# A change to a kernel

A Trainium2 kernel in Tile for eight cores. Each change is traced through the code before it is run; then its result is given, and at the end why.

## The inputs

From the reference program:

~~~python
kernel_name = 'mk_macaron_d1_jaxref_r8_06abbe'
_drawn_inputs = setup_float32
def setup_float32(seed: int=0):
    np.random.seed(seed)
    _w = jnp.asarray
    def _L0_attn_setup():
        import jax, jax.numpy as jnp
        import numpy as np
        EMBED = 128
        HEADS = 16
        key = jax.random.key(0)
        ks = jax.random.split(key, 6)
        N, S = (1, 512)
        half = EMBED // 2
        x = jax.random.normal(ks[0], (N, S, EMBED), dtype=jnp.float32)
        Wq = jax.random.normal(ks[1], (half, half), dtype=jnp.float32) * 0.02
        Wk = jax.random.normal(ks[2], (half, half), dtype=jnp.float32) * 0.02
        Wv = jax.random.normal(ks[3], (half, half), dtype=jnp.float32) * 0.02
        Wo = jax.random.normal(ks[4], (EMBED, half), dtype=jnp.float32) * 0.02
        bo = jnp.zeros((EMBED,), dtype=jnp.float32)
        return {'x': x, 'Wq': Wq, 'Wk': Wk, 'Wv': Wv, 'Wo': Wo, 'bo': bo}
    _L0_attn_in = _L0_attn_setup()
    def _L0_ffn_setup():
        import jax, jax.numpy as jnp
        import numpy as np
        E, TOP_K, D, H = (8, 2, 128, 256)
        B, S = (2, 256)
        key = jax.random.key(0)
        ks = jax.random.split(key, 10)
        s = 0.02
        return {'x': jax.random.normal(ks[0], (B, S, D), dtype=jnp.float32), 'gate_w': jax.random.normal(ks[1], (E, D), dtype=jnp.float32) * s, 'gate_b': jnp.zeros((E,), dtype=jnp.float32), 'w0': jax.random.normal(ks[2], (E, H, D), dtype=jnp.float32) * s, 'b0': jnp.zeros((E, H), dtype=jnp.float32), 'w1': jax.random.normal(ks[3], (E, H, D), dtype=jnp.float32) * s, 'b1': jnp.zeros((E, H), dtype=jnp.float32), 'w2': jax.random.normal(ks[4], (E, D, H), dtype=jnp.float32) * s, 'b2': jnp.zeros((E, D), dtype=jnp.float32)}
    _L0_ffn_in = _L0_ffn_setup()
    _d = {'L0_attn_x': _L0_attn_in['x'], 'L0_attn_Wq': _L0_attn_in['Wq'], 'L0_attn_Wk': _L0_attn_in['Wk'], 'L0_attn_Wv': _L0_attn_in['Wv'], 'L0_attn_Wo': _L0_attn_in['Wo'], 'L0_attn_bo': _L0_attn_in['bo'], 'L0_ffn_gate_w': _L0_ffn_in['gate_w'], 'L0_ffn_gate_b': _L0_ffn_in['gate_b'], 'L0_ffn_w0': _L0_ffn_in['w0'], 'L0_ffn_b0': _L0_ffn_in['b0'], 'L0_ffn_w1': _L0_ffn_in['w1'], 'L0_ffn_b1': _L0_ffn_in['b1'], 'L0_ffn_w2': _L0_ffn_in['w2'], 'L0_ffn_b2': _L0_ffn_in['b2']}
    _x0 = _d['L0_attn_x']
    _d['L0_attn_x'] = jax.random.normal(jax.random.fold_in(jax.random.key(0), 1), (16, 256, 128), dtype=_x0.dtype)
    del _x0
    return _d
def setup_float32(seed=0):
    import zlib
    import numpy as np
    out = dict(_drawn_inputs(seed))
    spreads = {'L0_attn_bo': (0.0, 0.1),
     'L0_ffn_gate_b': (0.0, 0.1),
     'L0_ffn_b0': (0.0, 0.8),
     'L0_ffn_b1': (0.0, 0.8),
     'L0_ffn_b2': (0.0, 0.1)}
    factors = {'L0_attn_Wq': 8.0,
     'L0_attn_Wk': 8.0,
     'L0_attn_Wv': 8.0,
     'L0_attn_Wo': 8.0,
     'L0_ffn_w0': 8.0,
     'L0_ffn_w1': 8.0,
     'L0_ffn_w2': 7.903}
    for name, (base, spread) in spreads.items():
        noise = np.random.default_rng([zlib.crc32(name.encode()), seed]).standard_normal(out[name].shape)
        drawn = base * np.exp(spread * noise) if base else spread * noise
        out[name] = jnp.asarray(drawn.astype(out[name].dtype))
    for name, factor in factors.items():
        out[name] = (out[name] * factor).astype(out[name].dtype)
    return out
def setup_inputs():
    return {k: jnp.asarray(v).astype(jnp.bfloat16) for k, v in setup_float32(0).items()}
~~~

## The kernel

This version passes the check below. Lines that stand in the diff are not repeated here, as marked.

~~~python
import concourse.bass as bass
from concourse import mybir
from concourse.libnrt import PhysicalAddress
from concourse.replica_groups import get_dma_mask_from_physical, logical_to_physical_core_id
# ... lines 5 to 11 stand in the diff
P = 128
E = 8
# ... lines 14 to 19 stand in the diff
    outs = [o[:] for o in outs]
    V, A, G, T = nc.vector, nc.scalar, nc.gpsimd, nc.tensor
# ... lines 22 to 31 stand in the diff
        w1T = sb.tile([P, 1, 2048], BF, name="w1T")
        w0T = sb.tile([P, 1, 2048], BF, name="w0T")
        w2T = sb.tile([P, 2, 1024], BF, name="w2T")
# ... lines 35 to 44 stand in the diff
        wvn = sb.tile([64, 64], BF, name="wvn")
# ... lines 46 to 110 stand in the diff
            for a in range(2):
                V.bn_stats(out=bs[:, a], in_=xt[:, a])
            for a in range(2):
                V.bn_aggr(out=mv[:, a], in_=bs[:, a])
            ve = wk.tile([P, 2], F32, name="ve")
            V.tensor_scalar(out=ve[:], in0=mv[:, :, 1], scalar1=1e-5, scalar2=None, op0=ALU.add)
# ... lines 117 to 289 stand in the diff
            for arm in tc.SwitchCoreId([ET.Pool, ET.SP], n=128):
                me = arm.logical % 8
                base = arm.logical - me
                root = PhysicalAddress.from_phys(logical_to_physical_core_id(base))
                masks = [get_dma_mask_from_physical(logical_to_physical_core_id(base + r), root.phys) for r in range(8)]
                if me == 0:
                    cc.wait_entry_barrier(synchronizes=[gath[0][:], gath[1][:]])
                    for s in range(2):
                        cc.wait_inc(cc.sems[s], sum(bin(m).count("1") for m in masks[1:]), acquire=[gath[s][:]])
                        nc.sync.dma_start(out=ov[s, :, 0], in_=y[s][:].rearrange("p a d -> p (a d)"))
                        nc.sync.dma_start(out=ov[s, :, 1:8], in_=gath[s][:, 1:8])
                else:
                    for s in range(2):
                        cc.remote_dma(gath[s][:, me], y[s][:].rearrange("p a d -> p (a d)"), remote_sem=cc.sems[s],
                                      pid=root.pnc, routing_id=root.rid, dma_engine_mask=masks[me])
~~~

## The check

Each version is built for the chip and then run in the instruction-level simulator with its race detector on. The run must end, and the outputs must be finite and agree with the reference within bounds. A version can fail by a data race, a semaphore race, a deadlock, NaN or inf, wrong values, a read of memory that it has not written, or a refusal by the build. The simulator fills memory that was never written with NaN and refuses most reads of bytes that still belong to an earlier tile. Tile gives a tile its slot at its first write; tiles of one tag take their slots in the order in which the code first writes them, while other ready work may be reordered; a deadlock over slots is found when the kernel is built.

## Change 1, to the kernel above

~~~diff
--- before.py
+++ after.py
@@ -5,7 +5,6 @@
 AF = mybir.ActivationFunctionType
 ALU = mybir.AluOpType
 F32 = mybir.dt.float32
-F32R = mybir.dt.float32r
 BF = mybir.dt.bfloat16
 FH = mybir.dt.float16
 ET = mybir.EngineType
@@ -14,6 +13,25 @@
 GS = 1.0 / 256.0
 def input_shard_spec():
     return {"L0_attn_x": (("core_a", "core_b", "hbm"), None, None)}
+def drain(g):
+    for _ in g:
+        pass
+def merge(*gw):
+    live = [[g, w, 0.0] for g, w in gw]
+    while live:
+        for it in list(live):
+            it[2] += it[1]
+            while it[2] >= 1.0:
+                it[2] -= 1.0
+                try:
+                    next(it[0])
+                except StopIteration:
+                    live.remove(it)
+                    break
+        yield
+def chain(*gs):
+    for g in gs:
+        yield from g
 def kernel(tc, ins, outs):
     nc = tc.nc
     ins = {k: v[:] for k, v in ins.items()}
@@ -22,10 +40,17 @@
     from contextlib import ExitStack
     with ExitStack() as st:
         sb = st.enter_context(tc.sbuf_pool(name="sb", bufs=1))
-        wk = st.enter_context(tc.sbuf_pool(name="wk", bufs=3))
-        ps = st.enter_context(tc.psum_pool(name="ps", bufs=4))
-        psm = st.enter_context(tc.psum_pool(name="psm", bufs=2))
-        pacc = st.enter_context(tc.psum_pool(name="pacc", bufs=2))
+        wk = st.enter_context(tc.sbuf_pool(name="wk", bufs=4))
+        ps = st.enter_context(tc.psum_pool(name="ps", bufs=1))
+        st.enter_context(tc.manual_schedule(engines={ET.PE, ET.Activation, ET.DVE, ET.Pool, ET.SP}))
+        def pt1(name, shape=(P, 512), dt=F32):
+            return ps.tile(list(shape), dt, name=name, tag="h1", bufs=3)
+        def pt0(name, shape=(P, 512), dt=F32):
+            return ps.tile(list(shape), dt, name=name, tag="h0", bufs=2)
+        def ptm(name, shape=(P, 512), dt=F32):
+            return ps.tile(list(shape), dt, name=name, tag="sm", bufs=1)
+        def pta(name, shape):
+            return ps.tile(list(shape), F32, name=name, tag="acc", bufs=2)
         x0 = sb.tile([P, 2, 2, P], BF, name="x0")
         xs = ins["L0_attn_x"].rearrange("n (p a) d -> p n a d", a=2)
         nc.sync.dma_start(out=x0[:], in_=xs)
@@ -35,10 +60,10 @@
         w1r = ins["L0_ffn_w1"].rearrange("e h d -> (e h) d")
         w0r = ins["L0_ffn_w0"].rearrange("e h d -> (e h) d")
         w2r = ins["L0_ffn_w2"].rearrange("e d h -> (e d) h")
-        b0r = sb.tile([1, 2048], BF, name="b0r")
-        b1r = sb.tile([1, 2048], BF, name="b1r")
+        b1q = sb.tile([64, 4, 2, P], BF, name="b1q")
+        b0g = sb.tile([64, 256], BF, name="b0g")
         gwn = sb.tile([E, P], BF, name="gwn")
-        gbn = sb.tile([E, 1], BF, name="gbn")
+        gbn = sb.tile([1, E], BF, name="gbn")
         b2n = sb.tile([E, P], BF, name="b2n")
         wqn = sb.tile([64, 64], BF, name="wqn")
         wkn = sb.tile([64, 64], BF, name="wkn")
@@ -46,65 +71,59 @@
         won = sb.tile([P, 64], BF, name="won")
         bor = sb.tile([1, P], BF, name="bor")
         A.dma_start(out=gwn[:], in_=ins["L0_ffn_gate_w"])
-        A.dma_start(out=gbn[:], in_=ins["L0_ffn_gate_b"].rearrange("(e o) -> e o", o=1))
-        A.dma_start(out=b1r[:], in_=ins["L0_ffn_b1"].rearrange("e h -> (e h)").rearrange("(o n) -> o n", o=1))
+        A.dma_start(out=gbn[:], in_=ins["L0_ffn_gate_b"].rearrange("(o e) -> o e", o=1))
+        b1v = ins["L0_ffn_b1"].rearrange("(k r) h -> r k h", r=2)
+        for r in range(2):
+            A.dma_start(out=b1q[32 * r:32 * r + 1].rearrange("p k a c -> p k (a c)"), in_=b1v[r:r + 1])
         nc.sync.dma_start_transpose(out=w1T[:, :, 0:1024], in_=w1r[0:1024])
-        A.dma_start(out=b0r[:], in_=ins["L0_ffn_b0"].rearrange("e h -> (e h)").rearrange("(o n) -> o n", o=1))
         nc.sync.dma_start_transpose(out=w0T[:, :, 0:1024], in_=w0r[0:1024])
         nc.sync.dma_start_transpose(out=w1T[:, :, 1024:2048], in_=w1r[1024:2048])
         nc.sync.dma_start_transpose(out=w0T[:, :, 1024:2048], in_=w0r[1024:2048])
         nc.sync.dma_start_transpose(out=w2T[:], in_=w2r)
+        warm = sb.tile([P, 1], F32, name="warm")
+        V.memset(warm[:], 0.0)
+        idf = sb.tile([P, P], F32, name="idf")
+        V.memset(idf[:], 0.0)
+        A.activation(warm[:], warm[:], AF.Silu)
+        G.affine_select(out=idf[:], in_=idf[:], pattern=[[-1, P]], compare_op=ALU.not_equal,
+                        fill=1.0, base=0, channel_multiplier=1)
+        b0gz = V.memset(b0g[:], 0.0)
+        for r in range(2):
+            A.dma_start(out=b0g[32 * r:32 * r + E], in_=ins["L0_ffn_b0"])
         A.dma_start(out=b2n[:], in_=ins["L0_ffn_b2"])
         A.dma_start(out=wqn[:], in_=ins["L0_attn_Wq"])
         A.dma_start(out=wkn[:], in_=ins["L0_attn_Wk"])
         A.dma_start(out=wvn[:], in_=ins["L0_attn_Wv"])
         A.dma_start(out=won[:], in_=ins["L0_attn_Wo"])
         A.dma_start(out=bor[:], in_=ins["L0_attn_bo"].rearrange("(o n) -> o n", o=1))
-        idf = sb.tile([P, P], F32, name="idf")
-        V.memset(idf[:], 0.0)
-        G.affine_select(out=idf[:], in_=idf[:], pattern=[[-1, P]], compare_op=ALU.not_equal,
-                        fill=1.0, base=0, channel_multiplier=1)
-        idr = sb.tile([P, P], F32R, name="idr")
-        V.tensor_copy(out=idr[:], in_=idf[:])
+        nhalf = sb.tile([P, 2], F32, name="nhalf")
+        G.memset(nhalf[:], -0.5)
+        one1 = sb.tile([64, 256], BF, name="one1")
+        V.memset(one1[:], 1.0)
+        onef = sb.tile([1, P], F32, name="onef")
+        V.memset(onef[:], 1.0)
+        gx = [sb.tile([P, 2, P], FH, name=f"gx{s}") for s in range(2)]
+        for s in range(2):
+            V.memset(gx[s][:], 0.0)
         idh = sb.tile([P, P], FH, name="idh")
-        V.tensor_copy(out=idh[:], in_=idf[:])
         idb = sb.tile([P, P], BF, name="idb")
-        V.tensor_copy(out=idb[:], in_=idf[:])
-        cen = sb.tile([P, P], BF, name="cen")
-        V.tensor_scalar(out=cen[:], in0=idf[:], scalar1=-1.0 / P, scalar2=None, op0=ALU.add)
-        onr = sb.tile([1, P], BF, name="onr")
-        V.memset(onr[:], 1.0 / P)
-        one1 = sb.tile([1, P], BF, name="one1")
-        V.memset(one1[:], 1.0)
-        nhalf = sb.tile([P, 2], F32, name="nhalf")
-        V.memset(nhalf[:], -0.5)
-        sel = sb.tile([E, E, P], F32R, name="sel")
-        V.tensor_copy(out=sel[:], in_=idf[0:E, 0:E].unsqueeze(2).to_broadcast([E, E, P]))
-        gsum = sb.tile([E, 1], F32, name="gsum")
-        V.tensor_reduce(out=gsum[:], in_=gwn[:], axis=mybir.AxisListType.X, op=ALU.add)
-        gadj = sb.tile([E, 1], F32, name="gadj")
-        V.tensor_tensor(out=gadj[:], in0=gbn[:], in1=gsum[:], op=ALU.subtract)
-        V.tensor_scalar(out=gadj[:], in0=gadj[:], scalar1=1.0 / P, scalar2=None, op0=ALU.mult)
-        gwc = sb.tile([E, P], F32, name="gwc")
-        V.tensor_scalar(out=gwc[:], in0=gwn[:], scalar1=gadj[:, 0:1], scalar2=None, op0=ALU.add)
-        pg = psm.tile([P, 512], F32, name="pg", tag="sm")
-        T.matmul(pg[:, 0:E], lhsT=gwc[:], rhs=idf[0:E, 0:E], start=True, stop=True)
+        gbf = sb.tile([1, E], F32, name="gbf")
         gwT = sb.tile([P, E], F32, name="gwT")
-        V.tensor_copy(out=gwT[:], in_=pg[:, 0:E])
-        b2p = sb.tile([E, P], F32R, name="b2p")
-        G.tensor_copy(out=b2p[:], in_=b2n[:])
-        w1p = sb.tile([P, 2048], F32R, name="w1p")
-        w0p = sb.tile([P, 2048], F32R, name="w0p")
-        def prep(c):
-            cs = slice(512 * c, 512 * c + 512)
-            p1 = ps.tile([P, 512], F32, name="p1", tag="mm")
-            T.matmul(p1[:], lhsT=cen[:], rhs=w1T[:, 0, cs], start=True, stop=False)
-            T.matmul(p1[:], lhsT=onr[:], rhs=b1r[:, cs], start=False, stop=True)
-            A.copy(out=w1p[:, cs], in_=p1[:])
-            p0 = ps.tile([P, 512], F32, name="p0", tag="mm")
-            T.matmul(p0[:], lhsT=cen[:], rhs=w0T[:, 0, cs], start=True, stop=False)
-            T.matmul(p0[:], lhsT=onr[:], rhs=b0r[:, cs], start=False, stop=True)
-            V.tensor_copy(out=w0p[:, cs], in_=p0[:])
+        mk = sb.tile([64, 4], F32, name="mk")
+        selq = sb.tile([64, 4, P], FH, name="selq")
+        b0q = sb.tile([64, 4, 256], BF, name="b0q")
+        def consts():
+            V.tensor_copy(out=idb[:], in_=idf[:])
+            V.tensor_copy(out=idh[:], in_=idf[:])
+            V.tensor_copy(out=gbf[:], in_=gbn[:])
+            V.tensor_tensor(out=mk[:], in0=idf[0:64, 0:8:2], in1=idf[0:64, 33:41:2], op=ALU.add)
+            pg = ptm("pg", (P, 512), BF)
+            T.transpose(pg[:, 0:E], gwn[:], idb[0:E, 0:E])
+            V.tensor_copy(out=gwT[:], in_=pg[:, 0:E])
+        def consts2():
+            G.tensor_copy(out=selq[:], in_=mk[:].unsqueeze(2).to_broadcast([64, 4, P]))
+            G.tensor_tensor(out=b0q[:], in0=b0g[:].unsqueeze(1).to_broadcast([64, 4, 256]),
+                            in1=mk[:].unsqueeze(2).to_broadcast([64, 4, 256]), op=ALU.mult)
         def stats(xt):
             bs = wk.tile([P, 2, 6], F32, name="bs")
             mv = wk.tile([P, 2, 2], F32, name="mv")
@@ -117,173 +136,253 @@
             rs = wk.tile([P, 2], F32, name="rs")
             G.tensor_tensor(out=rs[:], in0=ve[:], in1=nhalf[:], op=ALU.pow)
             return mv, rs
-        def ffn(xt, yt, first, s):
-            mv, rs = stats(xt)
-            mb = wk.tile([P, 2], F32, name="mb")
-            V.tensor_tensor(out=mb[:], in0=mv[:, :, 0], in1=rs[:], op=ALU.mult)
-            V.tensor_scalar(out=mb[:], in0=mb[:], scalar1=-1.0, scalar2=1.0, op0=ALU.mult, op1=ALU.add)
-            xa = wk.tile([P, 2, P], F32, name="xa")
-            for a in range(2):
-                V.tensor_scalar(out=xa[:, a], in0=xt[:, a], scalar1=rs[:, a:a + 1], scalar2=mb[:, a:a + 1],
-                                op0=ALU.mult, op1=ALU.add)
-            px = psm.tile([P, 512], F32, name="px", tag="sm")
-            for a in range(2):
-                T.matmul(px[:, 128 * a:128 * a + 128], lhsT=xa[:, a], rhs=idf[:], start=True, stop=True)
-            xaT = wk.tile([P, 256], F32R, name="xaT")
-            V.tensor_copy(out=xaT[:], in_=px[:, 0:256])
-            xaF = wk.tile([P, 256], F32, name="xaF")
-            A.copy(out=xaF[:], in_=px[:, 0:256])
-            pl = psm.tile([P, 512], F32, name="pl", tag="sm")
-            for a in range(2):
-                T.matmul(pl[:, 8 * a:8 * a + 8], lhsT=xaF[:, 128 * a:128 * a + 128], rhs=gwT[:], start=True, stop=True)
-            lg = wk.tile([P, 2, E], F32, name="lg")
-            V.tensor_copy(out=lg[:], in_=pl[:, 0:16].rearrange("p (a e) -> p a e", a=2))
-            m8 = wk.tile([P, 2, 8], F32, name="m8")
-            for a in range(2):
-                V.max(out=m8[:, a], in_=lg[:, a])
-            dl = wk.tile([P, 2], F32, name="dl")
-            V.tensor_tensor(out=dl[:], in0=m8[:, :, 0], in1=m8[:, :, 1], op=ALU.subtract)
-            th = wk.tile([P, 2], F32, name="th")
-            A.activation(th[:], dl[:], AF.Tanh, scale=0.5)
-            t1 = wk.tile([P, 2], F32, name="t1")
-            t2 = wk.tile([P, 2], F32, name="t2")
-            V.tensor_scalar(out=t1[:], in0=th[:], scalar1=0.5 * GS, scalar2=None, op0=ALU.mult)
-            V.tensor_scalar(out=t2[:], in0=th[:], scalar1=-0.25 * GS, scalar2=0.25 * GS, op0=ALU.mult, op1=ALU.add)
-            g = wk.tile([P, 2, E], F32R, name="g")
-            ga = wk.tile([P, 2, E], F32, name="ga")
-            for a in range(2):
-                V.tensor_scalar(out=ga[:, a], in0=lg[:, a], scalar1=m8[:, a, 1:2], scalar2=t2[:, a:a + 1],
-                                op0=ALU.is_ge, op1=ALU.mult)
-            gb_ = wk.tile([P, 2, E], F32, name="gb_")
-            for a in range(2):
-                V.tensor_scalar(out=gb_[:, a], in0=lg[:, a], scalar1=m8[:, a, 1:2], scalar2=t1[:, a:a + 1],
-                                op0=ALU.is_gt, op1=ALU.mult)
-            V.tensor_tensor(out=g[:], in0=ga[:], in1=gb_[:], op=ALU.add)
-            pt = psm.tile([P, 512], F32, name="pt", tag="sm")
-            for a in range(2):
-                T.matmul(pt[0:E, 128 * a:128 * a + 128], lhsT=g[:, a], rhs=idr[:], start=True, stop=True)
-            gT = wk.tile([E, 256], F32R, name="gT")
-            V.tensor_copy(out=gT[:], in_=pt[0:E, 0:256])
-            acc = pacc.tile([P, 2, P], F32, name="acc", tag="acc")
-            for a in range(2):
-                T.matmul(acc[:, a], lhsT=gT[:, 128 * a:128 * a + 128], rhs=b2p[:], start=(a == 0), stop=False,
-                         skip_group_check=True)
-            xg = wk.tile([P, E, 256], F32R, name="xg", bufs=2)
-            for e2 in range(4):
-                if first and s == 0:
-                    prep(e2)
-                sils = []
-                for e in (2 * e2, 2 * e2 + 1):
-                    h1 = ps.tile([P, 2, 256], F32, name="h1", tag="mm")
+        class Ffn:
+            def __init__(self, xt, yt, s, modes):
+                self.xt, self.yt, self.s, self.modes = xt, yt, s, modes
+                self.sil = {}
+            def pre(self):
+                xt, s = self.xt, self.s
+                mv, rs = stats(xt)
+                yield
+                xh = wk.tile([P, 2, P], F32, name="xh")
+                for a in range(2):
+                    V.tensor_scalar(out=xh[:, a], in0=xt[:, a], scalar1=mv[:, a, 0:1], scalar2=rs[:, a:a + 1],
+                                    op0=ALU.subtract, op1=ALU.mult)
+                yield
+                px = ptm("px")
+                for a in range(2):
+                    T.matmul(px[:, 128 * a:128 * a + 128], lhsT=xh[:, a], rhs=idf[:], start=True, stop=True)
+                self.xhT = wk.tile([P, 256], FH, name="xhT")
+                V.tensor_copy(out=self.xhT[:], in_=px[:, 0:256])
+                xhF = wk.tile([P, 256], F32, name="xhF")
+                A.copy(out=xhF[:], in_=px[:, 0:256])
+                yield
+                pl = ptm("pl")
+                for a in range(2):
+                    T.matmul(pl[:, 8 * a:8 * a + 8], lhsT=xhF[:, 128 * a:128 * a + 128], rhs=gwT[:], start=True,
+                             stop=False)
+                    T.matmul(pl[:, 8 * a:8 * a + 8], lhsT=onef[:], rhs=gbf[:], start=False, stop=True)
+                lg = pl[:, 0:16].rearrange("p (a e) -> p a e", a=2)
+                yield
+                m8 = wk.tile([P, 2, 8], F32, name="m8")
+                for a in range(2):
+                    V.max(out=m8[:, a], in_=lg[:, a])
+                ms = wk.tile([P, 2], F32, name="ms")
+                for a in range(2):
+                    V.tensor_scalar(out=ms[:, a:a + 1], in0=m8[:, a, 0:1], scalar1=m8[:, a, 1:2], scalar2=-0.5,
+                                    op0=ALU.add, op1=ALU.mult)
+                th = wk.tile([P, 2, E], F32, name="th")
+                for a in range(2):
+                    A.activation(th[:, a], lg[:, a], AF.Tanh, bias=ms[:, a:a + 1])
+                mq = wk.tile([P, 2, E], F32, name="mq")
+                for a in range(2):
+                    V.tensor_scalar(out=mq[:, a], in0=lg[:, a], scalar1=m8[:, a, 1:2], scalar2=0.25 * GS,
+                                    op0=ALU.is_ge, op1=ALU.mult)
+                yield
+                for r in range(2):
+                    V.scalar_tensor_tensor(out=gx[s][:, :, 32 * r:32 * r + E], in0=th[:], scalar=1.0, in1=mq[:],
+                                           op0=ALU.add, op1=ALU.mult)
+                pt = ptm("pt", (P, 1024), FH)
+                for a in range(2):
+                    T.transpose(pt[:, 128 * a:128 * a + 128], gx[s][:, a], idh[:])
+                self.gT = wk.tile([64, 256], FH, name="gT")
+                V.tensor_copy(out=self.gT[:], in_=pt[0:64, 0:256])
+                yield
+            def h1(self):
+                for k in range(4):
+                    hs = [pt1("h1", (P, 2, 256)) for _ in range(2)]
                     for hh in range(2):
-                        T.matmul(h1[:, hh], lhsT=w1p[:, 256 * e + 128 * hh:256 * e + 128 * hh + 128], rhs=xaT[:],
-                                 start=True, stop=True)
-                    sl = wk.tile([P, 2, 256], F32, name="sl", bufs=6)
-                    A.activation(sl[:], h1[:], AF.Silu)
-                    sils.append(sl)
-                gbc = ps.tile([P, 2, 256], F32, name="gbc", tag="mm")
-                for k in range(2):
-                    T.matmul(gbc[:, k], lhsT=sel[:, 2 * e2 + k], rhs=gT[:], start=True, stop=True)
-                V.tensor_tensor(out=xg[:, 2 * e2:2 * e2 + 2], in0=gbc[:],
-                                in1=xaT[:].unsqueeze(1).to_broadcast([P, 2, 256]), op=ALU.mult)
-                for k in range(2):
-                    e = 2 * e2 + k
-                    h0 = ps.tile([P, 2, 256], F32, name="h0", tag="mm")
-                    for hh in range(2):
-                        T.matmul(h0[:, hh], lhsT=w0p[:, 256 * e + 128 * hh:256 * e + 128 * hh + 128], rhs=xg[:, e],
-                                 start=True, stop=True)
-                    ac = wk.tile([P, 2, 256], FH, name="ac", bufs=4)
-                    V.tensor_tensor(out=ac[:], in0=h0[:], in1=sils[k][:], op=ALU.mult)
+                        for r in range(2):
+                            T.matmul(hs[r][:, hh], lhsT=b1q[32 * r:32 * r + 1, k, hh], rhs=one1[32 * r:32 * r + 1],
+                                     start=(hh == 0), stop=False, tile_position=(32 * r, 0), skip_group_check=True)
+                    for r in range(2):
+                        e = 2 * k + r
+                        for hh in range(2):
+                            c = 256 * e + 128 * hh
+                            T.matmul(hs[r][:, hh], lhsT=w1T[:, 0, c:c + 128], rhs=self.xhT[:], start=False, stop=True,
+                                     skip_group_check=True)
+                        sl = wk.tile([P, 2, 256], F32, name="sl", bufs=17)
+                        A.activation(sl[:], hs[r][:], AF.Silu)
+                        self.sil[e] = sl
+                        yield
+            def gate(self, k):
+                gb = pt0("gb", (P, 2, 256))
+                for r in range(2):
+                    T.matmul(gb[:, r], lhsT=selq[32 * r:32 * r + E, k], rhs=self.gT[32 * r:32 * r + E],
+                             start=True, stop=True, tile_position=(32 * r, 0))
+                self.xg[k] = wk.tile([P, 2, 256], FH, name="xg", bufs=8)
+                xb = self.xhT[:].unsqueeze(1).to_broadcast([P, 2, 256])
+                if self.modes[k] == "D":
+                    V.tensor_tensor(out=self.xg[k][:], in0=gb[:], in1=xb, op=ALU.mult)
+                else:
+                    gs = wk.tile([P, 2, 256], FH, name="gs", bufs=4)
+                    A.copy(out=gs[:], in_=gb[:])
+                    (G if self.modes[k] == "P" else V).tensor_tensor(out=self.xg[k][:], in0=gs[:], in1=xb, op=ALU.mult)
+            def w2(self, k):
+                for r in range(2):
+                    e = 2 * k + r
                     for hh in range(2):
                         for a in range(2):
-                            T.matmul(acc[:, a], lhsT=ac[:, hh, 128 * a:128 * a + 128],
+                            T.matmul(self.acc[:, a], lhsT=self.act[e][:, hh, 128 * a:128 * a + 128],
                                      rhs=w2T[:, hh, 128 * e:128 * e + 128], start=False,
                                      stop=(e == E - 1 and hh == 1), skip_group_check=True)
-            V.scalar_tensor_tensor(out=yt[:], in0=acc[:], scalar=1.0 / GS, in1=xt[:], op0=ALU.mult, op1=ALU.add)
-        x1 = sb.tile([P, 2, 2, P], F32, name="x1")
-        x2 = sb.tile([P, 2, 2, P], F32, name="x2")
-        y = [sb.tile([P, 2, P], BF, name=f"y{s}") for s in range(2)]
-        for s in range(2):
-            ffn(x0[:, s], x1[:, s], True, s)
+            def rest(self):
+                self.xg, self.act = {}, {}
+                self.gate(0)
+                yield
+                self.gate(1)
+                yield
+                self.acc = pta("acc", (P, 2, P))
+                for a in range(2):
+                    T.matmul(self.acc[:, a], lhsT=self.gT[0:E, 128 * a:128 * a + 128], rhs=b2n[:], start=(a == 0),
+                             stop=False, skip_group_check=True)
+                for k in range(4):
+                    hs = [pt0("h0", (P, 2, 256)) for _ in range(2)]
+                    for hh in range(2):
+                        for r in range(2):
+                            T.matmul(hs[r][:, hh], lhsT=b0q[32 * r:32 * r + E, k, 128 * hh:128 * hh + 128],
+                                     rhs=self.gT[32 * r:32 * r + E], start=(hh == 0), stop=False,
+                                     tile_position=(32 * r, 0), skip_group_check=True)
+                    for r in range(2):
+                        e = 2 * k + r
+                        for hh in range(2):
+                            c = 256 * e + 128 * hh
+                            T.matmul(hs[r][:, hh], lhsT=w0T[:, 0, c:c + 128], rhs=self.xg[k][:, r], start=False,
+                                     stop=True, skip_group_check=True)
+                        ac = wk.tile([P, 2, 256], FH, name="ac", bufs=6)
+                        V.tensor_tensor(out=ac[:], in0=hs[r][:], in1=self.sil[e][:], op=ALU.mult)
+                        self.act[e] = ac
+                        yield
+                    if k < 2:
+                        self.gate(k + 2)
+                        yield
+                    if k > 0:
+                        self.w2(k - 1)
+                self.w2(3)
+                yield
+                V.scalar_tensor_tensor(out=self.yt, in0=self.acc[:], scalar=1.0 / GS, in1=self.xt, op0=ALU.mult,
+                                       op1=ALU.add)
+                yield
         wqp = sb.tile([64, 4, 4, 32], BF, name="wqp")
         wkp = sb.tile([64, 4, 4, 32], BF, name="wkp")
         wvT = sb.tile([64, 64], BF, name="wvT")
         woT = sb.tile([64, P], BF, name="woT")
-        G.memset(wqp[:], 0.0)
-        G.memset(wkp[:], 0.0)
-        for src, dst in ((wqn, wqp), (wkn, wkp)):
-            pw = psm.tile([P, 512], BF, name="pw", tag="sm")
-            T.transpose(pw[0:64, 0:64], src[:], idb[0:64, 0:64])
-            V.tensor_copy(out=dst[:, :, :, 0:4], in_=pw[0:64, 0:64].rearrange("p (j i d) -> p j i d", j=4, i=4))
-        pw = psm.tile([P, 512], BF, name="pw", tag="sm")
-        T.transpose(pw[0:64, 0:64], wvn[:], idb[0:64, 0:64])
-        V.tensor_copy(out=wvT[:], in_=pw[0:64, 0:64])
-        pw = psm.tile([P, 512], BF, name="pw", tag="sm")
-        T.transpose(pw[0:64, 0:P], won[:], idb[:])
-        V.tensor_copy(out=woT[:], in_=pw[0:64, 0:P])
         v1 = [sb.tile([P, 2, 16, 5], FH, name=f"v1_{s}") for s in range(2)]
-        for s in range(2):
-            G.memset(v1[s][:], 1.0)
-        def attn(xt, yt, s):
-            mv, rs = stats(xt)
-            xh = wk.tile([P, 2, 64], FH, name="xh")
-            for a in range(2):
-                V.tensor_scalar(out=xh[:, a], in0=xt[:, a, 0:64], scalar1=mv[:, a, 0:1], scalar2=rs[:, a:a + 1],
-                                op0=ALU.subtract, op1=ALU.mult)
-            pL = psm.tile([P, 512], FH, name="pL", tag="sm")
-            for a in range(2):
-                T.transpose(pL[0:64, 128 * a:128 * a + 128], xh[:, a], idh[:])
-            LT = wk.tile([64, 256], FH, name="LT")
-            V.tensor_copy(out=LT[:], in_=pL[0:64, 0:256])
-            qT = wk.tile([P, 4, 256], FH, name="qT", bufs=2)
-            kT = wk.tile([P, 4, 256], FH, name="kT", bufs=2)
-            for wsrc, dst in ((wkp, kT), (wqp, qT)):
+        def attn_w():
+            G.memset(wqp[:], 0.0)
+            G.memset(wkp[:], 0.0)
+            for s in range(2):
+                G.memset(v1[s][:], 1.0)
+            pw = ptm("pw", (64, 1024), BF)
+            T.transpose(pw[:, 0:64], wqn[:], idb[0:64, 0:64])
+            T.transpose(pw[:, 64:128], wkn[:], idb[0:64, 0:64])
+            T.transpose(pw[:, 128:192], wvn[:], idb[0:64, 0:64])
+            T.transpose(pw[:, 192:320], won[:], idb[:])
+            yield
+            V.tensor_copy(out=wqp[:, :, :, 0:4], in_=pw[:, 0:64].rearrange("p (j i d) -> p j i d", j=4, i=4))
+            V.tensor_copy(out=wkp[:, :, :, 0:4], in_=pw[:, 64:128].rearrange("p (j i d) -> p j i d", j=4, i=4))
+            yield
+            A.copy(out=wvT[:], in_=pw[:, 128:192])
+            A.copy(out=woT[:], in_=pw[:, 192:320])
+            yield
+        class Attn:
+            def __init__(self, xt, yt, s):
+                self.xt, self.yt, self.s = xt, yt, s
+            def pre(self):
+                xt, s = self.xt, self.s
+                mv, rs = stats(xt)
+                yield
+                xh = wk.tile([P, 2, 64], FH, name="xl")
+                for a in range(2):
+                    V.tensor_scalar(out=xh[:, a], in0=xt[:, a, 0:64], scalar1=mv[:, a, 0:1], scalar2=rs[:, a:a + 1],
+                                    op0=ALU.subtract, op1=ALU.mult)
+                yield
+                pL = ptm("pL", (64, 1024), FH)
+                for a in range(2):
+                    T.transpose(pL[:, 128 * a:128 * a + 128], xh[:, a], idh[:])
+                LT = wk.tile([64, 256], FH, name="LT")
+                V.tensor_copy(out=LT[:], in_=pL[:, 0:256])
+                yield
+                self.qT = wk.tile([P, 4, 256], FH, name="qT", bufs=2)
+                self.kT = wk.tile([P, 4, 256], FH, name="kT", bufs=2)
                 for j2 in range(2):
-                    pq = ps.tile([P, 2, 256], F32, name="pq", tag="mm")
-                    for k in range(2):
-                        T.matmul(pq[:, k], lhsT=wsrc[:, 2 * j2 + k].rearrange("p i d -> p (i d)"), rhs=LT[:],
-                                 start=True, stop=True)
-                    V.tensor_copy(out=dst[:, 2 * j2:2 * j2 + 2], in_=pq[:])
-            pv = psm.tile([P, 512], F32, name="pv", tag="sm")
-            for a in range(2):
-                T.matmul(pv[:, 64 * a:64 * a + 64], lhsT=LT[:, 128 * a:128 * a + 128], rhs=wvT[:], start=True, stop=True)
-            V.tensor_copy(out=v1[s][:, :, :, 0:4], in_=pv[:, 0:128].rearrange("p (a h d) -> p a h d", a=2, h=16))
-            av = pacc.tile([P, 2, 16, 5], F32, name="av", tag="acc")
-            for j in range(4):
-                pts = []
-                for i in range(4):
-                    en = ps.tile([P, 2, 256], F32, name="en", tag="mm")
+                    for wsrc, dst, eng in ((wkp, self.kT, V.tensor_copy), (wqp, self.qT, A.copy)):
+                        pq = pt0("pq", (P, 2, 256))
+                        for k in range(2):
+                            T.matmul(pq[:, k], lhsT=wsrc[:, 2 * j2 + k].rearrange("p i d -> p (i d)"), rhs=LT[:],
+                                     start=True, stop=True)
+                        eng(out=dst[:, 2 * j2:2 * j2 + 2], in_=pq[:])
+                        yield
+                    if j2 == 0:
+                        pv = ptm("pv")
+                        for a in range(2):
+                            T.matmul(pv[:, 64 * a:64 * a + 64], lhsT=LT[:, 128 * a:128 * a + 128], rhs=wvT[:],
+                                     start=True, stop=True)
+                        V.tensor_copy(out=v1[s][:, :, :, 0:4],
+                                      in_=pv[:, 0:128].rearrange("p (a h d) -> p a h d", a=2, h=16))
+                        yield
+            def av(self, h):
+                for qt in range(2):
                     for kt in range(2):
-                        T.matmul(en[:, kt], lhsT=kT[32 * i:32 * i + 32, j, 128 * kt:128 * kt + 128],
-                                 rhs=qT[32 * i:32 * i + 32, j], start=True, stop=True, tile_position=(32 * i, 0))
-                    pe = wk.tile([P, 2, 256], BF, name="pe", bufs=6)
-                    A.activation(pe[:], en[:], AF.Exp, scale=float(8.0 ** -0.5))
-                    pts.append(pe)
-                for i in range(4):
-                    h = 4 * j + i
-                    for qt in range(2):
-                        for kt in range(2):
-                            T.matmul(av[:, qt, h], lhsT=pts[i][:, kt, 128 * qt:128 * qt + 128], rhs=v1[s][:, kt, h],
-                                     start=(kt == 0), stop=(kt == 1))
-            rc = wk.tile([P, 2, 16], F32, name="rc")
-            V.reciprocal(out=rc[:], in_=av[:, :, :, 4])
-            on = wk.tile([P, 2, 16, 4], FH, name="on")
-            V.tensor_tensor(out=on[:], in0=av[:, :, :, 0:4], in1=rc[:].unsqueeze(3).to_broadcast([P, 2, 16, 4]),
-                            op=ALU.mult)
-            po = psm.tile([P, 512], FH, name="po", tag="sm")
-            for a in range(2):
-                T.transpose(po[0:64, 128 * a:128 * a + 128], on[:, a].rearrange("p h d -> p (h d)"), idh[:])
-            oT = wk.tile([64, 256], FH, name="oT")
-            V.tensor_copy(out=oT[:], in_=po[0:64, 0:256])
-            pz = psm.tile([P, 512], F32, name="pz", tag="sm")
-            for a in range(2):
-                T.matmul(pz[:, 128 * a:128 * a + 128], lhsT=oT[:, 128 * a:128 * a + 128], rhs=woT[:], start=True, stop=False)
-                T.matmul(pz[:, 128 * a:128 * a + 128], lhsT=one1[:], rhs=bor[:], start=False, stop=True)
-            V.tensor_tensor(out=yt[:], in0=pz[:, 0:256].rearrange("p (a d) -> p a d", a=2), in1=xt[:], op=ALU.add)
-        for s in range(2):
-            attn(x1[:, s], x2[:, s], s)
-        for s in range(2):
-            ffn(x2[:, s], y[s][:], False, s)
+                        T.matmul(self.avp[:, qt, h], lhsT=self.pe[h][:, kt, 128 * qt:128 * qt + 128],
+                                 rhs=v1[self.s][:, kt, h], start=(kt == 0), stop=(kt == 1))
+            def main(self):
+                self.avp = pta("av", (P, 2, 16, 5))
+                self.pe = {}
+                for h in range(16):
+                    j, i = divmod(h, 4)
+                    en = pt1("en", (P, 2, 256))
+                    for kt in range(2):
+                        T.matmul(en[:, kt], lhsT=self.kT[32 * i:32 * i + 32, j, 128 * kt:128 * kt + 128],
+                                 rhs=self.qT[32 * i:32 * i + 32, j], start=True, stop=True, tile_position=(32 * i, 0))
+                    self.pe[h] = wk.tile([P, 2, 256], BF, name="pe", bufs=6)
+                    A.activation(self.pe[h][:], en[:], AF.Exp, scale=float(8.0 ** -0.5))
+                    if h >= 2:
+                        self.av(h - 2)
+                    yield
+                self.av(14)
+                self.av(15)
+                yield
+            def post(self):
+                avp = self.avp
+                rc = wk.tile([P, 2, 16], F32, name="rc")
+                V.reciprocal(out=rc[:], in_=avp[:, :, :, 4])
+                on = wk.tile([P, 2, 16, 4], FH, name="on")
+                V.tensor_tensor(out=on[:], in0=avp[:, :, :, 0:4], in1=rc[:].unsqueeze(3).to_broadcast([P, 2, 16, 4]),
+                                op=ALU.mult)
+                yield
+                po = ptm("po", (64, 1024), FH)
+                for a in range(2):
+                    T.transpose(po[:, 128 * a:128 * a + 128], on[:, a].rearrange("p h d -> p (h d)"), idh[:])
+                oT = wk.tile([64, 256], FH, name="oT")
+                V.tensor_copy(out=oT[:], in_=po[:, 0:256])
+                yield
+                pz = ptm("pz")
+                for a in range(2):
+                    T.matmul(pz[:, 128 * a:128 * a + 128], lhsT=oT[:, 128 * a:128 * a + 128], rhs=woT[:], start=True,
+                             stop=False)
+                    T.matmul(pz[:, 128 * a:128 * a + 128], lhsT=one1[0:1, 0:P], rhs=bor[:], start=False, stop=True)
+                V.tensor_tensor(out=self.yt, in0=pz[:, 0:256].rearrange("p (a d) -> p a d", a=2), in1=self.xt,
+                                op=ALU.add)
+                yield
+        x1 = sb.tile([P, 2, 2, P], F32, name="x1")
+        x2 = sb.tile([P, 2, 2, P], F32, name="x2")
+        y = [sb.tile([P, 2, P], BF, name=f"y{s}") for s in range(2)]
+        FA, FB = Ffn(x0[:, 0], x1[:, 0], 0, "DDDD"), Ffn(x0[:, 1], x1[:, 1], 1, "PPPP")
+        TA, TB = Attn(x1[:, 0], x2[:, 0], 0), Attn(x1[:, 1], x2[:, 1], 1)
+        HA, HB = Ffn(x2[:, 0], y[0][:], 0, "DDDD"), Ffn(x2[:, 1], y[1][:], 1, "PPPP")
+        pa = FA.pre()
+        next(pa)
+        consts()
+        drain(pa)
+        consts2()
+        drain(merge((chain(FA.h1(), FB.h1()), 1.0), (FA.rest(), 1.0), (chain(FB.pre(), attn_w()), 1.0)))
+        drain(merge((FB.rest(), 1.0), (TA.pre(), 1.0)))
+        drain(merge((TA.main(), 1.0), (TB.pre(), 0.7)))
+        drain(merge((TB.main(), 1.0), (chain(TA.post(), HA.pre()), 0.7)))
+        drain(chain(TB.post()))
+        drain(merge((chain(HA.h1(), HB.h1()), 1.0), (HA.rest(), 1.0), (HB.pre(), 1.0)))
+        drain(HB.rest())
         gath = [sb.tile([P, 8, 256], BF, name=f"gath{s}") for s in range(2)]
         ov = outs[0].rearrange("(r s) (p a) d -> s p r (a d)", s=2, a=2)
         with tc.collective(replica_groups=[list(range(8))], shared_outs=[gath[0][:], gath[1][:]], sems=2) as cc:
~~~

### Trace

1. The hunks in order.
- Helpers: `F32R` goes, and `drain`, `merge` and `chain` are added.
- Pools: `wk` bufs=4. One PSUM pool with tags h1 (3), h0 (2), sm (1), acc (2). `manual_schedule` over five engines.
- Loads: `b1q`, `b0g` and `gbn` as a row.
- Constants: `gx`, `mk`, `selq`, `b0q`, `one1`, `onef`, `consts`, `consts2`.
- `ffn` becomes class `Ffn` with `pre`, `h1`, `gate`, `w2`, `rest`, using fp16 and raw weights.
- `attn` becomes `attn_w` and class `Attn`. The driver merges generators. The collective is unchanged.

2. PSUM space. Each tile is at most 2 KiB per partition: (P,512) F32 is 2048 B, (P,2,256) F32 is 2048 B, (P,1024) FH is 2048 B, and `av` is 2·16·5·4 = 640 B, padded to a bank. Slots are 3+2+1+2 = 8, exactly eight banks.

3. Does the single sm slot deadlock? In `pre`, `px` is read by V and A before `pl` is written; `pl` is read by `V.max`, Tanh and `mq` before `pt`. In each merge only one stream uses sm: `chain(FB.pre(), attn_w())`, `TA.pre`, `TB.pre`, `chain(TA.post(), HA.pre())`, `HB.pre`. `pg` is consumed in `consts()` before `px`. Every release precedes the next first write in program order, so no cycle forms.

4. Does h0, with two slots, deadlock when `FB.rest` meets `TA.pre`? At k=0 the bias matmuls take both slots. After r=0, V reads `hs[0]`, then yields. `TA.pre` then writes one `pq`, takes the freed slot, and copies it out before its own yield. After r=1, `hs[1]` is free too. For k=1 and k=3 the order repeats. The reads always precede reuse in code order, so this closes.

5. Other rotations. `sl` has 17 slots for FA's 8 and FB's 8; HA reuses FA's after `ac` read them. `pe` with 6: `pe[6]` needs `av(0)`, issued at h=2. `ac` with 6: at most four live before `w2(k-1)`. acc: the third tile, `av` of TA, reuses FA's accumulator, already read into x1. `self.xhT` of FB is set on the third trip of its `pre`, and `FB.h1` starts on trip 9. `sil[0]` is written on h1's first trip, while `rest` reads it on its third.

6. Who writes the new constants? `mk[:,k]` adds `idf` columns 2k and 33+2k: rows 2k and 32+(2k+1) get 1.0. So `selq[32r:32r+8,k]` picks expert 2k+r. `b0q` masks `b0g`, zeroed and then loaded at rows 0–7 and 32–39. `b1q` rows 0 and 32 hold experts 2k and 2k+1, matching `one1` rows 0 and 32. `gx` is zeroed, then filled at columns 0–7 and 32–39, so `gT` carries the gates at both row groups. Every byte read has a writer.

7. Are the values right? With ms = −(m1+m2)/2, Tanh gives ±tanh((m1−m2)/2) for the top two, and 0.25·GS·(1+th) is the old `ga+gb_` sum. Removing `cen` while using `xh` without +1 and adding b1 and gates×b0 directly gives the same algebra. fp16 gates near 0.001 keep normal precision. Operand mixes of bf16 with fp16 occurred already in `acc` and `av`. Nothing suggests wrong values.

8. Written bits in `hs`. For hh=0 the bias has start=True, clearing the bank; for hh=1 it has start=False and overwrites on clear bits; the weight matmuls then add. Under the Trainium skill's PSUM page, `first_mm` clears the whole bank over the quadrants written, so the order serves. Row group 0 writes `hs[0]` and row group 1 writes `hs[1]`: two tiles, two banks.

9. Is the same separation kept in `gate`? The lines are `gb = pt0("gb", (P, 2, 256))` and, for r in 0..1, `T.matmul(gb[:, r], lhsT=selq[32 * r:32 * r + E, k], rhs=self.gT[32 * r:32 * r + E], start=True, stop=True, tile_position=(32 * r, 0))`. `gb` is 2048 B, one bank. r=0 runs on row tile (0,0), writing bytes 0–1023. r=1 runs on row tile (32,0), writing bytes 1024–2047 of the same bank on all 128 partitions, so all four quadrants are shared.

10. Does something order the two? They are back to back on TensorE with no semaphore between. The TensorE page states that matmuls to distinct row groups run concurrently, starting about 4 ns apart, while N=256 streams for over 100 ns. Completion in issue order does not stop the overlap. The PSUM page states that different row tiles may not access one bank at once, that software must synchronise them, and that two such writes in one bank × quadrant raise the collision. Disjoint columns do not help. Automatic dependencies give two TensorE instructions only queue order. Nothing in `gate` closes it.

11. Is it reached, and how often? `FA.rest` calls `gate(0)` on its first trip, so the first FFN meets it. It recurs for k=0..3 in FA, FB, HA and HB: 16 pairs. The old gate broadcast used `sel[:, 2 * e2 + k]` over one row group at partition 0 for both halves, so this pairing is new. `en` uses row tiles too, but each head has its own bank and both kt halves use the same row tile.

12. Remaining places. GpSimd operands (`gs`, `xhT`, `mk`, `b0g`, `ve`) are all SBUF. Each VectorE instruction has at most one PSUM tensor. `pq` and `pv` use K=64 from partition 0, with no row split. `acc`'s first K=8 matmul starts at partition 0 and the later ones use the full array, which includes that row group.

13. Weighing. Slots, values and coverage close. The one open point is `gb`: two concurrent row tiles writing one PSUM bank, on every schedule, from the first gate. The forecast is a PSUM bank conflict reported as a data race, with the remaining doubt being whether the detector follows pairs within TensorE.

Verdict before the run: it fails with a data race (chance of passing: 23 in 100).

### Result

The version failed with a data race.

~~~text
concourse.bass_interp.WorkerRaceCondition: Worker process crashed during simulation: 1 (exit code 1), 2 (exit code 1), 3 (exit code 1), 4 (exit code 1), 5 (exit code 1), 6 (exit code 1), 7 (exit code 1), 8 (exit code 1)
Worker 1 raised bass_rust.PsumBankConflict: PSUM bank conflict (core 0): PE WRITE(gb_236) and the earlier PE WRITE(gb_236) both use PSUM bank 4, partitions 0-31, and nothing orders them: the earlier instruction is PE instruction #26 and engine PE is only synchronized with PE instructions through #12. PSUM collision: two Tensor Engine matmuls from different row tiles (stationary operands at SBUF partitions 0 and 32, tiling mode 32x128) write the same PSUM bank quadrant (partitions 0-127 and 0-127) without ordering. The PE array runs different row tiles of one tiling mode concurrently; on trn2 t [cut]
Prior Instruction I-237 :  PE Matmult wait:S[DVE_88]>=29 out=[dt.float32@gb_236_set:[[512, 128], [1, 256]]] in=[dt.float16@gT_222_set:[[256, 8], [1, 256]], dt.float16@selq_161_set:[[512, 8], [1, 128]]] start_tensor_calc=True stop_tensor_calc=True tile_size=(32, 128) tile_position=(0, 0) ldweights=False  layer=timed_kernel
Current Instruction I-238 :  PE Matmult out=[dt.float32@gb_236_set+256:[[512, 128], [1, 256]]] in=[dt.float16@gT_222_set+8192:[[256, 8], [1, 256]], dt.float16@selq_161_set+16384:[[512, 8], [1, 128]]] start_tensor_calc=True stop_tensor_calc=True tile_size=(32, 128) tile_position=(32, 0) ldweights=False  update:S[PE_88]+=2 layer=timed_kernel
Prior Instruction Traceback:
File "kernel.py", line 379, in kernel
drain(merge((chain(FA.h1(), FB.h1()), 1.0), (FA.rest(), 1.0), (chain(FB.pre(), attn_w()), 1.0)))
File "kernel.py", line 17, in drain
for _ in g:
File "kernel.py", line 27, in merge
next(it[0])
~~~

## Trying a fix

Steps 9 and 10 found this fault. I-237 and I-238 are the r=0 and r=1 matmuls of `gate`, at tile positions (0, 0) and (32, 0), and bank 4 holds `gb_236`. The repair gives each row tile its own h0 slot.

~~~diff
--- before.py
+++ after.py
@@ -207,15 +207,17 @@
                         yield
             def gate(self, k):
-                gb = pt0("gb", (P, 2, 256))
+                gb = [pt0("gb", (P, 256)) for _ in range(2)]
                 for r in range(2):
-                    T.matmul(gb[:, r], lhsT=selq[32 * r:32 * r + E, k], rhs=self.gT[32 * r:32 * r + E],
+                    T.matmul(gb[r][:], lhsT=selq[32 * r:32 * r + E, k], rhs=self.gT[32 * r:32 * r + E],
                              start=True, stop=True, tile_position=(32 * r, 0))
                 self.xg[k] = wk.tile([P, 2, 256], FH, name="xg", bufs=8)
                 xb = self.xhT[:].unsqueeze(1).to_broadcast([P, 2, 256])
                 if self.modes[k] == "D":
-                    V.tensor_tensor(out=self.xg[k][:], in0=gb[:], in1=xb, op=ALU.mult)
+                    for r in range(2):
+                        V.tensor_tensor(out=self.xg[k][:, r], in0=gb[r][:], in1=self.xhT[:], op=ALU.mult)
                 else:
                     gs = wk.tile([P, 2, 256], FH, name="gs", bufs=4)
-                    A.copy(out=gs[:], in_=gb[:])
+                    for r in range(2):
+                        A.copy(out=gs[:, r], in_=gb[r][:])
                     (G if self.modes[k] == "P" else V).tensor_tensor(out=self.xg[k][:], in0=gs[:], in1=xb, op=ALU.mult)
             def w2(self, k):
~~~

Each of the 16 gate pairs now writes two PSUM banks, so its row tiles share none, and a later tile in either slot waits for the reader. The eight-bank total is unchanged. A gate needs both h0 slots, but the preceding `hs` tiles and any `pq` are read before it in code order, so no slot cycle appears. The other row-split matmuls already use separate banks. The remaining risk is a later fault that the early stop hid. Chance of passing: 79 in 100.

The patched version passed the check.

The run confirms that separate tiles for r=0 and r=1 clear the conflict, with values in bounds; the patched version was not run on a chip. The patch cures the fault and keeps both row groups. It gives up the gate's single h0 slot: each gate now occupies both, so an h0 tile that follows finds no spare one, and its multiply or its PSUM copy becomes two instructions. No other printed place needs mending.

## Why change 1 failed

The deciding rule is in the Trainium skill's PSUM page: different row tiles may not access one bank at the same time, and software must synchronize them. Tile adds only queue order between two TensorE instructions. Before the change both halves used one row group, which kept them in one row tile. A chip would be harmed too: that page measured error 1004 for such writes at four or more fp32 columns, and these have 256.

The trace in hindsight. The forecast was right, by the right cause. Steps 9 and 10 decided it. Step 11's 16 pairs recount as 4 passes times 4 values of k.

Step 4 is false in its interleaving. `TA.pre` yields after `stats`, after `xl` and after `LT`, so its first `pq` comes on trip four, after r=1 of k=0 and not after r=0. At k=1 the turn of `TA.pre` that follows r=0, on trip six, writes `pv`, which is an sm tile, and the last `pq` comes on trip eight, before k=2, so nothing repeats at k=3. The conclusion stands, because each h0 tile is still read before its slot is reused. The patched version, where a gate takes both slots, also built without a deadlock. Step 11's remark that each head of `en` has its own bank is too strong: the 16 heads rotate through the three h1 slots. Neighbouring heads use different banks, and a bank comes back to another row tile only after the Exp has read the earlier tile, so its conclusion stands. Step 5's trip counts hold: `rest` yields after `gate(0)` and after `gate(1)`, so it reads `sil[0]` on trip three, and `FA.h1` yields 8 times, so `FB.h1` starts on trip 9.

The result settles step 13's doubt for this pair: the detector does follow two TensorE matmuls from different row tiles of one tiling mode that write one PSUM bank quadrant. The pass of the patched version shows that the values and coverage, which the early stop had left untested, hold in the check.

To carry over. When matmuls are split over row groups with `tile_position`, check that outputs from different row tiles of one tiling mode do not share a PSUM bank quadrant, or that a wait for the earlier write to complete, or an explicit drain, comes before the later one; disjoint columns of one bank quadrant and queue order do not separate them.
